# Attention stages: encoder rows staged in the normalised-input buffer, with the matching waits, and the ScalarE order within a slot

A Trainium2 kernel in raw Bass, reviewed for correctness before it was run.

## The reference

~~~python
import numpy as np
import jax
import jax.numpy as jnp
def _softmax(x, axis=-1):
    return jax.nn.softmax(x, axis=axis)
def _gelu(x):
    return jax.nn.gelu(x, approximate=True)
def _silu(x):
    return jax.nn.silu(x)
def _sigmoid(x):
    return jax.nn.sigmoid(x)
def _layernorm(x, axis=-1, eps=1e-05):
    m = jnp.mean(x, axis=axis, keepdims=True)
    v = jnp.var(x, axis=axis, keepdims=True)
    return (x - m) / jnp.sqrt(v + eps)
def _scatter_add(tgt, idx, src, axis=0):
    return tgt.at[idx].add(src)
def _segment_sum(src, seg, n):
    return jax.ops.segment_sum(src, seg, n)
kernel_name = 'mk_xattn_seq_d2_seqx_r4_e066d5'
def setup_inputs(seed: int=0):
    np.random.seed(seed)
    _w = jnp.asarray
    def _rec_inputs():
        import jax
        import jax.numpy as jnp
        _rk = jax.random.key(seed)
        x = -0.0002928 + 1 * jax.random.normal(jax.random.fold_in(_rk, 1), (8, 256, 512), jnp.float32)
        _lenS = 256 - jax.random.randint(jax.random.fold_in(_rk, 7), (8,), 0, max(1, 256 // 4) + 1, jnp.int32)
        _lenS2 = 256 - jax.random.randint(jax.random.fold_in(_rk, 8), (8,), 0, max(1, 256 // 4) + 1, jnp.int32)
        _ctx_2048P = jax.random.normal(jax.random.fold_in(_rk, 11), (8, 16, 512), jnp.float32)
        _ctx_2048c = jax.random.dirichlet(jax.random.fold_in(_rk, 511), 0.3 * jnp.ones((16,), jnp.float32), (8, 256))
        _ctx_2048t = jnp.einsum('bsk,bkd->bsd', _ctx_2048c, _ctx_2048P)
        _ctx_2048t = _ctx_2048t * jax.lax.rsqrt(jnp.mean(jnp.square(_ctx_2048t)) + 1e-12) * 0.953939
        ctx_2048 = -1.39393e-06 + 0.999914 * (_ctx_2048t + 0.3 * jax.random.normal(jax.random.fold_in(_rk, 611), (8, 256, 512), jnp.float32))
        _validS = jnp.arange(256)[None, :] < _lenS[:, None]
        _validS2 = jnp.arange(256)[None, :] < _lenS2[:, None]
        _causal = jnp.tril(jnp.ones((256, 256), dtype=bool))
        mask_1x1xSxS2_fc1 = jnp.where(jnp.broadcast_to(_validS2[0:1, None, None, :], (1, 1, 256, 256)), 1.0, 0.0).astype(jnp.float32)
        mask_Bx1xSxS2_ff1 = jnp.where(jnp.ones((8, 1, 256, 256), dtype=bool), 1.0, 0.0).astype(jnp.float32)
        mask_Bx1xSxS2_ff0 = jnp.where(jnp.ones((8, 1, 256, 256), dtype=bool), 0.0, -1000000000.0).astype(jnp.float32)
        return (x, ctx_2048, mask_1x1xSxS2_fc1, mask_Bx1xSxS2_ff1, mask_Bx1xSxS2_ff0)
    x, ctx_2048, mask_1x1xSxS2_fc1, mask_Bx1xSxS2_ff1, mask_Bx1xSxS2_ff0 = _rec_inputs()
    def _L0_xattn_setup():
        import jax, jax.numpy as jnp
        import numpy as np
        H = 512
        NH = 16
        HD = H // NH
        EPS = 1e-05
        def gelu(x):
            return 0.5 * x * (1.0 + jnp.tanh(0.7978845608028654 * x * (1.0 + 0.044715 * x * x)))
        def layernorm(x, scale, bias):
            m = jnp.mean(x, axis=-1, keepdims=True)
            v = jnp.mean(jnp.square(x - m), axis=-1, keepdims=True)
            return (x - m) * jax.lax.rsqrt(v + EPS) * scale + bias
        def split_heads(x):
            b, s, _ = x.shape
            return x.reshape(b, s, NH, HD).transpose(0, 2, 1, 3)
        def merge_heads(x):
            b, nh, s, hd = x.shape
            return x.transpose(0, 2, 1, 3).reshape(b, s, nh * hd)
        def attention(q, k, v, mask):
            scores = jnp.einsum('bhqd,bhkd->bhqk', q, k) / jnp.sqrt(jnp.float32(HD))
            scores = scores * mask - 10000.0 * (1.0 - mask)
            probs = jax.nn.softmax(scores, axis=-1)
            return jnp.einsum('bhqk,bhkd->bhqd', probs, v)
        key = jax.random.key(seed)
        ks = jax.random.split(key, 16)
        b, s, t = (2, 256, 256)
        w = lambda k, i, o: jax.random.normal(k, (i, o), jnp.float32) * 0.02
        inp = {'hidden_states': jax.random.normal(ks[0], (b, s, H), jnp.float32), 'encoder_states': jax.random.normal(ks[1], (b, t, H), jnp.float32), 'ltor_mask': jnp.tril(jnp.ones((1, 1, s, s), jnp.float32)), 'cross_mask': jnp.ones((b, 1, s, t), jnp.float32), 'ln1_s': jnp.ones((H,), jnp.float32), 'ln1_b': jnp.zeros((H,), jnp.float32), 'w_qkv': w(ks[2], H, 3 * H), 'b_qkv': jnp.zeros((3 * H,), jnp.float32), 'w_ao': w(ks[3], H, H), 'b_ao': jnp.zeros((H,), jnp.float32), 'ln2_s': jnp.ones((H,), jnp.float32), 'ln2_b': jnp.zeros((H,), jnp.float32), 'w_q': w(ks[4], H, H), 'b_q': jnp.zeros((H,), jnp.float32), 'w_kv': w(ks[5], H, 2 * H), 'b_kv': jnp.zeros((2 * H,), jnp.float32), 'w_co': w(ks[6], H, H), 'b_co': jnp.zeros((H,), jnp.float32), 'ln3_s': jnp.ones((H,), jnp.float32), 'ln3_b': jnp.zeros((H,), jnp.float32), 'w1': w(ks[7], H, 4 * H), 'b1': jnp.zeros((4 * H,), jnp.float32), 'w2': w(ks[8], 4 * H, H), 'b2': jnp.zeros((H,), jnp.float32)}
        return inp
    _L0_xattn_all = _L0_xattn_setup()
    _L0_xattn_in = {k: v for k, v in _L0_xattn_all.items() if k in ('ln1_s', 'ln1_b', 'w_qkv', 'b_qkv', 'w_ao', 'b_ao', 'ln2_s', 'ln2_b', 'w_q', 'b_q', 'w_kv', 'b_kv', 'w_co', 'b_co', 'ln3_s', 'ln3_b', 'w1', 'b1', 'w2', 'b2')}
    del _L0_xattn_all
    def _L1_xattn_setup():
        import jax, jax.numpy as jnp
        import numpy as np
        H = 512
        NH = 32
        KVH = 8
        HD = H // NH
        GROUPS = NH // KVH
        EPS = 1e-06
        B, L, S = (4, 256, 256)
        def _gqa_forward(hidden_state, encoder_hidden_state, encoder_attention_mask, Wq, bq, Wk, bk, Wv, bv, Wo, bo, gamma, beta):
            b, l, _ = hidden_state.shape
            s = encoder_hidden_state.shape[1]
            q = hidden_state @ Wq + bq
            k = encoder_hidden_state @ Wk + bk
            v = encoder_hidden_state @ Wv + bv
            q = q.reshape(b, l, KVH, GROUPS, HD).transpose(0, 2, 3, 1, 4)
            k = k.reshape(b, s, KVH, HD).transpose(0, 2, 1, 3)
            v = v.reshape(b, s, KVH, HD).transpose(0, 2, 1, 3)
            scale = 1.0 / jnp.sqrt(jnp.asarray(HD, q.dtype))
            scores = jnp.einsum('bkgld,bksd->bkgls', q, k) * scale
            scores = scores + encoder_attention_mask[:, :, None, :, :]
            attn = jax.nn.softmax(scores, axis=-1)
            out = jnp.einsum('bkgls,bksd->bkgld', attn, v)
            out = out.transpose(0, 3, 1, 2, 4).reshape(b, l, H)
            out = out @ Wo + bo
            x = out + hidden_state
            mu = jnp.mean(x, axis=-1, keepdims=True)
            var = jnp.var(x, axis=-1, keepdims=True)
            return (x - mu) * jax.lax.rsqrt(var + EPS) * gamma + beta
        key = jax.random.key(seed)
        ks = jax.random.split(key, 12)
        sd = 0.02
        return {'hidden_state': jax.random.normal(ks[0], (B, L, H), jnp.float32), 'encoder_hidden_state': jax.random.normal(ks[1], (B, S, H), jnp.float32), 'encoder_attention_mask': jnp.zeros((B, 1, L, S), jnp.float32), 'Wq': jax.random.normal(ks[2], (H, H), jnp.float32) * sd, 'bq': jnp.zeros((H,), jnp.float32), 'Wk': jax.random.normal(ks[3], (H, KVH * HD), jnp.float32) * sd, 'bk': jnp.zeros((KVH * HD,), jnp.float32), 'Wv': jax.random.normal(ks[4], (H, KVH * HD), jnp.float32) * sd, 'bv': jnp.zeros((KVH * HD,), jnp.float32), 'Wo': jax.random.normal(ks[5], (H, H), jnp.float32) * sd, 'bo': jnp.zeros((H,), jnp.float32), 'gamma': jnp.ones((H,), jnp.float32), 'beta': jnp.zeros((H,), jnp.float32)}
    _L1_xattn_all = _L1_xattn_setup()
    _L1_xattn_in = {k: v for k, v in _L1_xattn_all.items() if k in ('Wq', 'bq', 'Wk', 'bk', 'Wv', 'bv', 'Wo', 'bo', 'gamma', 'beta')}
    del _L1_xattn_all
    return {'x': x, 'ctx_2048': ctx_2048, 'mask_1x1xSxS2_fc1': mask_1x1xSxS2_fc1, 'mask_Bx1xSxS2_ff1': mask_Bx1xSxS2_ff1, 'mask_Bx1xSxS2_ff0': mask_Bx1xSxS2_ff0, 'L0_xattn_ln1_s': _L0_xattn_in['ln1_s'], 'L0_xattn_ln1_b': _L0_xattn_in['ln1_b'], 'L0_xattn_w_qkv': _L0_xattn_in['w_qkv'], 'L0_xattn_b_qkv': _L0_xattn_in['b_qkv'], 'L0_xattn_w_ao': _L0_xattn_in['w_ao'], 'L0_xattn_b_ao': _L0_xattn_in['b_ao'], 'L0_xattn_ln2_s': _L0_xattn_in['ln2_s'], 'L0_xattn_ln2_b': _L0_xattn_in['ln2_b'], 'L0_xattn_w_q': _L0_xattn_in['w_q'], 'L0_xattn_b_q': _L0_xattn_in['b_q'], 'L0_xattn_w_kv': _L0_xattn_in['w_kv'], 'L0_xattn_b_kv': _L0_xattn_in['b_kv'], 'L0_xattn_w_co': _L0_xattn_in['w_co'], 'L0_xattn_b_co': _L0_xattn_in['b_co'], 'L0_xattn_ln3_s': _L0_xattn_in['ln3_s'], 'L0_xattn_ln3_b': _L0_xattn_in['ln3_b'], 'L0_xattn_w1': _L0_xattn_in['w1'], 'L0_xattn_b1': _L0_xattn_in['b1'], 'L0_xattn_w2': _L0_xattn_in['w2'], 'L0_xattn_b2': _L0_xattn_in['b2'], 'L1_xattn_Wq': _L1_xattn_in['Wq'], 'L1_xattn_bq': _L1_xattn_in['bq'], 'L1_xattn_Wk': _L1_xattn_in['Wk'], 'L1_xattn_bk': _L1_xattn_in['bk'], 'L1_xattn_Wv': _L1_xattn_in['Wv'], 'L1_xattn_bv': _L1_xattn_in['bv'], 'L1_xattn_Wo': _L1_xattn_in['Wo'], 'L1_xattn_bo': _L1_xattn_in['bo'], 'L1_xattn_gamma': _L1_xattn_in['gamma'], 'L1_xattn_beta': _L1_xattn_in['beta']}
def reference(x, ctx_2048, mask_1x1xSxS2_fc1, mask_Bx1xSxS2_ff1, mask_Bx1xSxS2_ff0, L0_xattn_ln1_s, L0_xattn_ln1_b, L0_xattn_w_qkv, L0_xattn_b_qkv, L0_xattn_w_ao, L0_xattn_b_ao, L0_xattn_ln2_s, L0_xattn_ln2_b, L0_xattn_w_q, L0_xattn_b_q, L0_xattn_w_kv, L0_xattn_b_kv, L0_xattn_w_co, L0_xattn_b_co, L0_xattn_ln3_s, L0_xattn_ln3_b, L0_xattn_w1, L0_xattn_b1, L0_xattn_w2, L0_xattn_b2, L1_xattn_Wq, L1_xattn_bq, L1_xattn_Wk, L1_xattn_bk, L1_xattn_Wv, L1_xattn_bv, L1_xattn_Wo, L1_xattn_bo, L1_xattn_gamma, L1_xattn_beta):
    import jax
    import jax.numpy as jnp
    def _L0_xattn_ref(hidden_states, encoder_states, ltor_mask, cross_mask, ln1_s, ln1_b, w_qkv, b_qkv, w_ao, b_ao, ln2_s, ln2_b, w_q, b_q, w_kv, b_kv, w_co, b_co, ln3_s, ln3_b, w1, b1, w2, b2):
        import jax, jax.numpy as jnp
        import numpy as np
        H = 512
        NH = 16
        HD = H // NH
        EPS = 1e-05
        def gelu(x):
            return 0.5 * x * (1.0 + jnp.tanh(0.7978845608028654 * x * (1.0 + 0.044715 * x * x)))
        def layernorm(x, scale, bias):
            m = jnp.mean(x, axis=-1, keepdims=True)
            v = jnp.mean(jnp.square(x - m), axis=-1, keepdims=True)
            return (x - m) * jax.lax.rsqrt(v + EPS) * scale + bias
        def split_heads(x):
            b, s, _ = x.shape
            return x.reshape(b, s, NH, HD).transpose(0, 2, 1, 3)
        def merge_heads(x):
            b, nh, s, hd = x.shape
            return x.transpose(0, 2, 1, 3).reshape(b, s, nh * hd)
        def attention(q, k, v, mask):
            scores = jnp.einsum('bhqd,bhkd->bhqk', q, k) / jnp.sqrt(jnp.float32(HD))
            scores = scores * mask - 10000.0 * (1.0 - mask)
            probs = jax.nn.softmax(scores, axis=-1)
            return jnp.einsum('bhqk,bhkd->bhqd', probs, v)
        ln_out = layernorm(hidden_states, ln1_s, ln1_b)
        qkv = ln_out @ w_qkv + b_qkv
        q, k, v = jnp.split(qkv, 3, axis=-1)
        ctx = merge_heads(attention(split_heads(q), split_heads(k), split_heads(v), ltor_mask))
        attn_out = ctx @ w_ao + b_ao
        x = hidden_states + attn_out
        ln_out = layernorm(x, ln2_s, ln2_b)
        q = ln_out @ w_q + b_q
        kv = encoder_states @ w_kv + b_kv
        k, v = jnp.split(kv, 2, axis=-1)
        ctx = merge_heads(attention(split_heads(q), split_heads(k), split_heads(v), cross_mask))
        cross_out = ctx @ w_co + b_co
        x = x + cross_out
        ln_out = layernorm(x, ln3_s, ln3_b)
        mlp_out = gelu(ln_out @ w1 + b1) @ w2 + b2
        return x + mlp_out
    def _L1_xattn_ref(hidden_state, encoder_hidden_state, encoder_attention_mask, Wq, bq, Wk, bk, Wv, bv, Wo, bo, gamma, beta):
        import jax, jax.numpy as jnp
        import numpy as np
        H = 512
        NH = 32
        KVH = 8
        HD = H // NH
        GROUPS = NH // KVH
        EPS = 1e-06
        B, L, S = (4, 256, 256)
        def _gqa_forward(hidden_state, encoder_hidden_state, encoder_attention_mask, Wq, bq, Wk, bk, Wv, bv, Wo, bo, gamma, beta):
            b, l, _ = hidden_state.shape
            s = encoder_hidden_state.shape[1]
            q = hidden_state @ Wq + bq
            k = encoder_hidden_state @ Wk + bk
            v = encoder_hidden_state @ Wv + bv
            q = q.reshape(b, l, KVH, GROUPS, HD).transpose(0, 2, 3, 1, 4)
            k = k.reshape(b, s, KVH, HD).transpose(0, 2, 1, 3)
            v = v.reshape(b, s, KVH, HD).transpose(0, 2, 1, 3)
            scale = 1.0 / jnp.sqrt(jnp.asarray(HD, q.dtype))
            scores = jnp.einsum('bkgld,bksd->bkgls', q, k) * scale
            scores = scores + encoder_attention_mask[:, :, None, :, :]
            attn = jax.nn.softmax(scores, axis=-1)
            out = jnp.einsum('bkgls,bksd->bkgld', attn, v)
            out = out.transpose(0, 3, 1, 2, 4).reshape(b, l, H)
            out = out @ Wo + bo
            x = out + hidden_state
            mu = jnp.mean(x, axis=-1, keepdims=True)
            var = jnp.var(x, axis=-1, keepdims=True)
            return (x - mu) * jax.lax.rsqrt(var + EPS) * gamma + beta
        return _gqa_forward(hidden_state, encoder_hidden_state, encoder_attention_mask, Wq, bq, Wk, bk, Wv, bv, Wo, bo, gamma, beta)
    x = _L0_xattn_ref(x, ctx_2048, mask_1x1xSxS2_fc1, mask_Bx1xSxS2_ff1, L0_xattn_ln1_s, L0_xattn_ln1_b, L0_xattn_w_qkv, L0_xattn_b_qkv, L0_xattn_w_ao, L0_xattn_b_ao, L0_xattn_ln2_s, L0_xattn_ln2_b, L0_xattn_w_q, L0_xattn_b_q, L0_xattn_w_kv, L0_xattn_b_kv, L0_xattn_w_co, L0_xattn_b_co, L0_xattn_ln3_s, L0_xattn_ln3_b, L0_xattn_w1, L0_xattn_b1, L0_xattn_w2, L0_xattn_b2)
    x = _L1_xattn_ref(x, ctx_2048, mask_Bx1xSxS2_ff0, L1_xattn_Wq, L1_xattn_bq, L1_xattn_Wk, L1_xattn_bk, L1_xattn_Wv, L1_xattn_bv, L1_xattn_Wo, L1_xattn_bo, L1_xattn_gamma, L1_xattn_beta)
    return x
_drawn_inputs = setup_inputs
def setup_inputs(seed=0):
    import zlib
    import numpy as np
    out = dict(_drawn_inputs(seed))
    spreads = {'L0_xattn_ln1_s': (1.0, 0.6),
     'L0_xattn_ln1_b': (0.0, 0.4),
     'L0_xattn_b_qkv': (0.0, 0.1),
     'L0_xattn_b_ao': (0.0, 0.1),
     'L0_xattn_ln2_s': (1.0, 0.6),
     'L0_xattn_ln2_b': (0.0, 0.8),
     'L0_xattn_b_q': (0.0, 2.0),
     'L0_xattn_b_kv': (0.0, 0.1),
     'L0_xattn_b_co': (0.0, 0.1),
     'L0_xattn_ln3_s': (1.0, 0.2),
     'L0_xattn_ln3_b': (0.0, 0.327),
     'L0_xattn_b1': (0.0, 0.1),
     'L0_xattn_b2': (0.0, 0.1),
     'L1_xattn_bq': (0.0, 0.8),
     'L1_xattn_bk': (0.0, 2.0),
     'L1_xattn_bv': (0.0, 0.1),
     'L1_xattn_bo': (0.0, 0.1),
     'L1_xattn_gamma': (1.0, 0.2),
     'L1_xattn_beta': (0.0, 0.1)}
    factors = {'L0_xattn_w_q': 7.436, 'L1_xattn_Wq': 7.532, 'L1_xattn_Wk': 7.344}
    for name, (base, spread) in spreads.items():
        noise = np.random.default_rng([zlib.crc32(name.encode()), seed]).standard_normal(out[name].shape)
        drawn = base * np.exp(spread * noise) if base else spread * noise
        out[name] = jnp.asarray(drawn.astype(out[name].dtype))
    for name, factor in factors.items():
        out[name] = (out[name] * factor).astype(out[name].dtype)
    return out
~~~

## The kernel before

This version passed the check below.

Parts that the change does not touch are left out, as marked.

~~~python
from collections import namedtuple
from contextlib import ExitStack, contextmanager
import concourse.bass as bass
import numpy as np
from concourse import mybir
F32 = mybir.dt.float32
F32R = mybir.dt.float32r
ALU = mybir.AluOpType
ACT = mybir.ActivationFunctionType
P = 128
BATCHES, TOKENS, D = 8, 256, 512
TOK = TOKENS // P
KT = D // P
TILES = BATCHES * TOK
GROUPS = D // P
QUAD = 4
ROWS = 32
STAGED = 4
BIG = 3.0e38
GELU_C, GELU_A = 0.7978845608028654, 0.044715
def at(batch, per, extra=0):
    r, k = batch
    return r * (2 * per) + (k * per + extra)
def wait(eng, sem, value):
    if not isinstance(value, int) or value > 0:
        eng.wait_ge(sem, value)
def passed(eng, sem, value, count):
    wait(eng, sem, value)
    if not isinstance(value, int):
        eng.sem_inc(count, 1)
def nxt(batch):
    return batch[0], batch[1] + 1
def prv(batch):
    return batch[0], batch[1] - 1
def over_batches(eng, step):
# ... lines 36 to 42 left out
def semaphores(nc, ctx, stage, names, **sets):
    sems = {name: ctx.enter_context(nc.semaphore(f"{stage}_{name}")) for name in names.split()}
    return namedtuple("Signals", [*sems, *sets])(**sems, **sets)
def passes(nc, out, stationary, moving, first, last):
    (sh, sl), (mh, ml) = stationary, moving
    nc.tensor.matmul(out, sh, mh, start=first, stop=False)
    nc.tensor.matmul(out, sh, ml, start=False, stop=False)
    return nc.tensor.matmul(out, sl, mh, start=False, stop=last)
def chunks_of(w, high, low, rows, at_col, scale=None):
    n = w.shape[1]
    for k in range(rows // P):
        for c in range(0, n, 512):
            m = min(512, n - c)
            yield (w[k * P:(k + 1) * P, c:c + m], high[:, k, at_col + c:at_col + c + m],
                   low[:, k, at_col + c:at_col + c + m], scale)
def load_chunks(sp, chunks, ring, s, start=0, end=None):
    for n, (src, _, _, _) in list(enumerate(chunks))[start:end]:
        wait(sp, s.w_split, n - STAGED + 1)
        sp.dma_start(ring[:, n % STAGED, 0:src.shape[1]], src).then_inc(s.w_in[n % STAGED], 16)
def landed(ring, n, shape):
    chunk = ring[:, n % STAGED, 0:int(np.prod(shape[1:]))]
    return chunk if len(shape) == 2 else chunk.rearrange("p (g c) -> p g c", g=shape[1])
def high_chunks(nc, act, chunks, ring, s, start=0, end=None):
    for n, (src, high, _, scale) in list(enumerate(chunks))[start:end]:
        act.wait_ge(s.w_in[n % STAGED], 16 * (n // STAGED + 1))
        nc.scalar.activation(high, landed(ring, n, high.shape), ACT.Copy,
                             scale=1.0 if scale is None else scale).then_inc(s.w_high, 1)
def low_chunks(nc, dve, chunks, ring, s, start=0, end=None):
    for n, (src, high, low, scale) in list(enumerate(chunks))[start:end]:
        dve.wait_ge(s.w_high, n + 1)
        nc.vector.scalar_tensor_tensor(out=low, in0=landed(ring, n, high.shape),
                                       scalar=1.0 if scale is None else scale, in1=high.bitcast(F32),
                                       op0=ALU.mult, op1=ALU.subtract).then_inc(s.w_split, 1)
def row_of(vector, n):
    return vector.rearrange("(a n) -> a n", a=1).broadcast_to([P, n])
def attention_stage(nc, ctx, name, shared, out, *, q_src, weights, biases, norm, mask, mask_kind,
                    enc, heads, kv_heads, first_stage=False):
    x, mean, rstd, stats, ident, banks = (shared[n] for n in ("x", "mean", "rstd", "stats", "ident", "banks"))
    HD = D // heads
    KVD = kv_heads * HD
    REP = heads // kv_heads
    K = 3 * ROWS
    NU = heads
    NQ = NU // QUAD
    PER_GROUP = P // HD
    CLASSES = P // ROWS
    HALF = NU // 2
    QPG = PER_GROUP // QUAD
    QS = -1.0 / float(np.sqrt(HD))
    multiply = mask_kind != "added"
    mask_bufs = 1 if mask_kind == "shared" else 2
    small = HD < 32
    LAG, PROBS = (4, 8) if small else (3, 4)
    TAIL = LAG + 3
    def sb(n, shape, dt=F32):
        return ctx.enter_context(nc.sbuf_tensor(f"{name}_{n}", shape, dt))
    q_w, k_w, v_w, o_w = weights
    q_b, k_b, v_b, o_b = biases
    cols = {"q": 0, "k": D, "o": 2 * D, "v": 3 * D}
    NC = 3 * D + KVD
    w_hi, w_lo = sb("w_hi", [P, KT, NC], F32R), sb("w_lo", [P, KT, NC], F32R)
    xn = sb("xn", [P, TOK, D])
    enc_in = sb("enc_in", [P, D]) if enc is not None else None
    xt_hi, xt_lo = sb("xt_hi", [P, KT, TOKENS], F32R), sb("xt_lo", [P, KT, TOKENS], F32R)
    part_slots = 4 if small else 2
    part_hi, part_lo = (sb(n, [P, part_slots, 2, TOKENS], F32R) for n in ("part_hi", "part_lo"))
    q_stack, k_stack = (sb(n, [K, D // ROWS, TOKENS], F32R) for n in ("q_stack", "k_stack"))
    value = sb("value", [P, 2, TOK, kv_heads, 3 * HD]) if small else sb("value", [P, 2, TOK, D])
    masks = sb("masks", [P, mask_bufs, TOK, TOKENS])
    offset = sb("offset", [P, mask_bufs, TOK, TOKENS]) if multiply else masks
    prob = sb("prob", [P, PROBS, TOK, TOKENS])
    ring = prob[:, :, :, :].rearrange("p s t n -> p s (t n)")
    neg_max, sums, inv = (sb(n, [P, PROBS, TOK]) for n in ("neg_max", "sums", "inv"))
    prob_t = sb("prob_t", [P, 2 * QUAD, TOK, TOKENS])
    ctx_hi, ctx_lo = sb("ctx_hi", [P, GROUPS, TOKENS], F32R), sb("ctx_lo", [P, GROUPS, TOKENS], F32R)
    q_bias, k_bias = sb("q_bias", [P, GROUPS]), sb("k_bias", [P, GROUPS])
    v_bias, o_bias = sb("v_bias", [P, KVD]), sb("o_bias", [P, D])
    if norm:
        n_scale, n_bias = sb("n_scale", [P, D]), sb("n_bias", [P, D])
    score_bank, pt_bank = banks[0:2], banks[2:4]
    ctx_bank, proj_bank = [banks[4], banks[7]], banks[5:7]
    def out_bank(t):
        return proj_bank[(out_at + t) % 2][:, :]
    w_in = [ctx.enter_context(nc.semaphore(f"{name}_w_in{i}")) for i in range(STAGED)]
    stacked = {}
    s = semaphores(nc, ctx, name, """
        const_in w_high w_split x_in neg_bias value_zero stats_in std_in rstd_in
        normed scaled affine enc_loaded mask_loaded offset_in
        proj_done high_done proj_free scores_done masked k_bias_zero weight_zero maxed exp_done inv_done prob_done
        turned pt_even pt_odd pv_done ctx_high ctx_split out_done x_biased out_added stats_done
        sp_passed pool_passed dve_passed""", w_in=w_in, stacked=stacked)
    if small:
        table = [("turn_x", 0, 3, 3, None), ("turn_x", 1, 4, 4, None), ("q", 0, 6, 7, 0), ("q", 1, 8, 9, 1),
                 ("turn_enc", 0, 10, 10, None), ("turn_enc", 1, 12, 12, None), ("k", 0, 17, 19, 2),
                 ("k", 1, 21, 23, 3), ("v", 0, 24, 25, None), ("v", 1, 26, 27, None)]
        out_slots, out_at, ctx_slots = (12, 13, 14, 15), 6, (17, 21, 29, 37)
    elif enc is not None:
        table = [("turn_x", 0, 3, 3, None), ("turn_x", 1, 4, 4, None), ("q", 0, 5, 6, 0), ("q", 1, 7, 8, 1),
                 ("turn_enc", 0, 9, 9, None), ("turn_enc", 1, 9, 9, None), ("k", 0, 10, 11, 0),
                 ("k", 1, 14, 15, 0), ("v", 0, 16, 17, None), ("v", 1, 17, 18, None)]
        out_slots, out_at, ctx_slots = (11, 12, 12, 13), 7, (14, 15, 17, 20)
    else:
        table = [("turn_x", 0, 3, 3, None), ("turn_x", 1, 4, 4, None), ("k", 0, 5, 6, 0), ("q", 0, 7, 8, 1),
                 ("k", 1, 12, 13, 0), ("q", 1, 14, 15, 1), ("v", 0, 16, 17, None), ("v", 1, 17, 18, None)]
        out_slots, out_at, ctx_slots = (9, 10, 11, 12), 4, (13, 14, 16, 20)
    uses = [u[:2] for u in table]
    halves = [u[2:4] for u in table]
    part_slot = {u[:2]: u[4] for u in table if u[4] is not None}
    NP = len(uses)
    left_at = [u[3] + (0 if "turn" in u[0] else 1) for u in table]
    assert all(a <= b for a, b in zip(left_at, left_at[1:])) and left_at[-1] <= left_at[0] + NU
    assert NP % 2 == 0
    index = {u: j for j, u in enumerate(uses)}
    highs = [u for u in uses if u[0] != "v"]
    NH = len(highs)
    parts = [u for u in uses if u[0] in "qk"]
    order = sorted(parts, key=lambda u: (u[1], index[u]))
    stacked.update({u: ctx.enter_context(nc.semaphore(f"{name}_stacked_{u[0]}{u[1]}")) for u in parts})
    N_DMA = 3 * CLASSES
    N_CONST = 7 if small else 6 if norm else 4
# ... lines 163 to 171 left out
    def evacuated_at(t, b, project, finish):
        late = [(j, b) for j in range(NP) if left_at[j] == t + NU and finish]
        return late + [(j, nxt(b)) for j in range(NP) if left_at[j] == t and project]
    def unit_at(t, lag, b, attend, finish):
        if t >= lag:
            return [(t - lag, b)] if attend else []
        return [(t - lag + NU, prv(b))] if finish else []
    def head_of(u):
        if not small:
            return u
        g, r = divmod(u, PER_GROUP)
# ... lines 183 to 186 left out
    for key in key_order:
        chunk_start[key] = len(chunks)
        if small and key == "k":
            for k in range(KT):
                views = [part[:, k, D:2 * D].rearrange("p (g c) -> p g c", g=kv_heads) for part in (w_hi, w_lo)]
                for c in (0, 3 * HD):
                    chunks.append((k_w[k * P:(k + 1) * P, :], views[0][:, :, c:c + HD], views[1][:, :, c:c + HD], None))
        else:
            chunks += list(chunks_of(w_of[key], w_hi, w_lo, D, cols[key], QS if key == "q" else None))
        chunk_end[key] = len(chunks)
    split_before = {0: [key_order[0]]}
    for key, nxt_key in zip(key_order, key_order[1:]):
        split_before.setdefault(index[(key, 0)], []).append(nxt_key)
    def w_part(key, k, a, b):
        c = cols[key]
        return w_hi[:, k, c + a:c + b], w_lo[:, k, c + a:c + b]
    block = ctx.enter_context(nc.Block())
    @block.sync
    def _(sp):
        small_in = [(q_bias[:, :], q_b.rearrange("(j p) -> p j", p=P)),
                    (v_bias[:, :], row_of(v_b, KVD)), (o_bias[:, :], row_of(o_b, D))]
        if small:
            sp.wait_ge(s.k_bias_zero, 1)
            for half in range(2):
                for c in (0, 3 * HD):
                    small_in.append((k_bias[64 * half + c:64 * half + c + HD, :],
                                     k_b.rearrange("(j g d) -> g d j", g=2, d=HD)[half]))
        else:
            small_in.append((k_bias[:, :], k_b.rearrange("(j p) -> p j", p=P)))
        if norm:
            small_in += [(n_scale[:, :], row_of(norm[0], D)), (n_bias[:, :], row_of(norm[1], D))]
        if first_stage:
            for b in range(BATCHES):
                sp.dma_start(x[:, TOK * b:TOK * (b + 1), :],
                             shared["x_dram"][b].rearrange("(t p) d -> p t d", p=P)).then_inc(s.x_in, 16)
        for dst, src in small_in:
            sp.dma_start(dst, src, allow_slow_non_contiguous=True).then_inc(s.const_in, 16)
        def load_enc(b, t):
            rows = enc.rearrange("b (t p) d -> (b t) p d", p=P)
            n = at(b, TOK, t)
            src = rows[n] if isinstance(n, int) else rows[bass.ds(n, 1)].rearrange("a p d -> (a p) d")
            sp.dma_start(enc_in[:, :], src).then_inc(s.enc_loaded, 16)
        def load_mask(b):
            n = at(b, 1)
            src = mask[0:1] if mask_kind == "shared" else mask[bass.ds(n, 1)] if not isinstance(n, int) else mask[n:n + 1]
            sp.dma_start(masks[:, b[1] % mask_bufs, :, :],
                         src.rearrange("a b (t p) n -> p (a b t) n", p=P)).then_inc(s.mask_loaded, 16)
        def stack(u, p):
            passed(sp, s.proj_free, at(p, NP, index[u] + 1), s.sp_passed)
            passed(sp, s.scores_done, at(prv(p), NU, (u[1] + 1) * HALF), s.sp_passed)
            stack_of = q_stack if u[0] == "q" else k_stack
            for r in range(CLASSES):
                for part in range(3):
                    low = part == (1 if u[0] == "q" else 2)
                    src = (part_lo if low else part_hi)[r * ROWS:(r + 1) * ROWS, part_slot[u], :, :]
                    g = 2 * CLASSES * u[1] + r
                    dst = stack_of[part * ROWS:(part + 1) * ROWS, g:g + CLASSES + 1:CLASSES, :]
                    sp.dma_start(dst.bitcast(F32), src.bitcast(F32)).then_inc(s.stacked[u], 16)
        def step(b, attend, project, finish):
            if not project:
                return
            p = nxt(b)
            if not attend:
                load_mask(p)
                if enc is not None:
                    load_enc(p, 0)
                load_chunks(sp, chunks, ring, s, 0, chunk_end[key_order[1]])
                if enc is not None:
                    sp.wait_ge(s.proj_done, index[("turn_enc", 0)] + 1)
                    load_enc(p, 1)
                load_chunks(sp, chunks, ring, s, chunk_end[key_order[1]], None)
                for u in order:
                    stack(u, p)
                return
            if enc is not None:
                passed(sp, s.proj_done, at(prv(p), NP, index[("turn_enc", 1)] + 1), s.sp_passed)
                load_enc(p, 0)
            if mask_kind != "shared":
                passed(sp, s.maxed, at(b, NU, 0), s.sp_passed)
                load_mask(p)
            if enc is not None:
                passed(sp, s.proj_done, at(p, NP, index[("turn_enc", 0)] + 1), s.sp_passed)
                load_enc(p, 1)
            for u in order:
                stack(u, p)
        over_batches(sp, step)
    @block.gpsimd
    def _(pool):
        if first_stage:
            nc.gpsimd.memset(ident[:, :], 0.0).then_inc(shared["ident_in"], 1)
            pool.wait_ge(shared["ident_in"], 1)
            nc.gpsimd.affine_select(out=ident[:, :], in_=ident[:, :], compare_op=ALU.not_equal, fill=1.0,
                                    base=0, pattern=[[-1, P]], channel_multiplier=1).then_inc(shared["ident_in"], 1)
        if small:
            nc.gpsimd.memset(k_bias[:, :], 0.0).then_inc(s.k_bias_zero, 1)
            nc.gpsimd.memset(w_hi[:, :, D:2 * D].bitcast(F32), 0.0).then_inc(s.weight_zero, 1)
            nc.gpsimd.memset(w_lo[:, :, D:2 * D].bitcast(F32), 0.0).then_inc(s.weight_zero, 1)
            nc.gpsimd.memset(value[:, :, :, :, :], 0.0).then_inc(s.value_zero, 1)
        pool.wait_ge(s.const_in, 16 * N_CONST)
        nc.gpsimd.tensor_scalar(q_bias[:, :], q_bias[:, :], QS, None, ALU.mult).then_inc(s.neg_bias, 1)
        def affine(p, i):
            t = i // 2
            if i % 2 == 0:
                pool.wait_ge(s.normed, at(p, TOK, t + 1))
                nc.gpsimd.tensor_tensor(xn[:, t, :], xn[:, t, :], n_scale[:, :], ALU.mult).then_inc(s.scaled, 1)
            else:
                pool.wait_ge(s.scaled, at(p, TOK, t + 1))
                nc.gpsimd.tensor_tensor(xn[:, t, :], xn[:, t, :], n_bias[:, :], ALU.add).then_inc(s.affine, 1)
        def offsets(p):
            buf = p[1] % mask_bufs
# ... lines 297 to 301 left out
        def bias_x(b):
            wait(pool, s.normed, at(b, TOK, TOK))
            for t in range(TOK):
                tile = x[:, bass.ds(at(b, TOK, t), 1), :] if not isinstance(at(b, 1), int) else x[:, at(b, TOK, t):at(b, TOK, t) + 1, :]
                nc.gpsimd.tensor_tensor(tile, tile, o_bias[:, :].rearrange("p (a d) -> p a d", a=1),
                                        ALU.add).then_inc(s.x_biased, 1)
        def step(b, attend, project, finish):
            p = nxt(b)
            if not attend and project:
                if norm:
                    for i in range(2 * TOK):
# ... lines 313 to 328 left out
    def _(act):
# ... lines 330 to 336 left out
        def high(j, p):
            u = uses[j]
            bank = proj_bank[j % 2]
            act.wait_ge(s.proj_done, at(p, NP, j + 1))
            if u[0] in ("turn_x", "turn_enc"):
                nc.scalar.activation(xt_hi[:, :, u[1] * P:(u[1] + 1) * P], bank[:, :].rearrange("p (k t) -> p k t", k=KT),
                                     ACT.Copy).then_inc(s.high_done, 1)
                return
            slot = part_slot[u]
            same = [v for v in parts if part_slot[v] == slot]
            v = same[same.index(u) - 1]
            wait(act, s.stacked[v], at(p if index[v] < index[u] else prv(p), 16 * N_DMA, 16 * N_DMA))
            bias = q_bias if u[0] == "q" else k_bias
            for m in range(2):
# ... lines 351 to 353 left out
        def evacuate(u, b):
            act.wait_ge(s.turned, at(b, NU, u + 1))
            if u % QUAD < 2:
                wait(act, s.pv_done, at(b, NQ, u // QUAD - 1))
            nc.scalar.activation(prob_t[:, u % (2 * QUAD), :, :].rearrange("p t n -> p (t n)"), pt_bank[u % 2][:, :],
                                 ACT.Copy).then_inc(s.pt_odd if u % 2 else s.pt_even, 1)
        def exponentials(u, b):
            act.wait_ge(s.maxed, at(b, NU, u + 1))
            for h in range(TOK):
                pr = prob[:, u % PROBS, h, :]
                ins = nc.scalar.activation(pr, pr, ACT.Exp, bias=neg_max[:, u % PROBS, h:h + 1], scale=-1.0,
                                           accum_out=sums[:, u % PROBS, h:h + 1])
            ins.then_inc(s.exp_done, 1)
        def context_high(g, b):
            act.wait_ge(s.pv_done, at(b, NQ, (g + 1) * QPG))
            wait(act, s.out_done, at(b, TOK))
            nc.scalar.activation(ctx_hi[:, g, :], ctx_bank[g % 2][:, 0:TOKENS], ACT.Copy).then_inc(s.ctx_high, 1)
        def step(b, attend, project, finish):
            if not attend and project:
                for j in range(NP):
                    for key in split_before.get(j, [])[1 if j == 0 else 0:]:
                        high_chunks(nc, act, chunks, ring, s, chunk_start[key], chunk_end[key])
                    if uses[j] in highs:
                        high(j, nxt(b))
                return
            for t in range(NU if attend else TAIL):
                for u, ub in unit_at(t, LAG, b, attend, finish):
                    if not small or u % 2 == 0:
                        evacuate(u, ub)
                if attend:
                    exponentials(t, b)
                for j, p in evacuated_at(t, b, project, finish and attend):
                    if uses[j] in highs:
                        high(j, p)
                for g in range(GROUPS):
                    for gb in in_slot(t, ctx_slots[g], b, attend, finish):
                        context_high(g, gb)
        over_batches(act, step)
    @block.tensor
    def _(pe):
        if first_stage:
            pe.wait_ge(shared["ident_in"], 2)
        def project_use(j, half, p):
            u = uses[j]
            bank = proj_bank[j % 2]
            if half == 0:
                wait(pe, s.proj_free, at(p, NP, j - 1))
                if out_at <= j < out_at + TOK:
                    wait(pe, s.out_added, at(prv(prv(p)), TOK, j - out_at + 1))
            if u[0] in ("turn_x", "turn_enc"):
                if half == 1:
                    return
                t = u[1]
                if u[0] == "turn_x":
                    pe.wait_ge(s.affine if norm else s.normed, at(p, TOK, t + 1))
                    src = xn[:, t, :]
                else:
                    pe.wait_ge(s.enc_loaded, at(p, 16 * TOK, 16 * (t + 1)))
                    src = enc_in[:, :]
                for k in range(KT):
                    ins = nc.tensor.transpose(bank[:, k * P:(k + 1) * P], src[:, k * P:(k + 1) * P], ident[:, :])
                ins.then_inc(s.proj_done, 1)
                return
            if half == 0:
                turned = index[("turn_enc" if enc is not None and u[0] in "kv" else "turn_x", 1)]
                pe.wait_ge(s.proj_free, at(p, NP, turned + 1))
                if isinstance(p[0], int) and p == (0, 0):
                    pe.wait_ge(s.w_split, chunk_end[u[0]])
            if u[0] == "v":
                for k in range(half * KT // 2, (half + 1) * KT // 2):
                    rows = xt_hi[:, k, u[1] * P:(u[1] + 1) * P], xt_lo[:, k, u[1] * P:(u[1] + 1) * P]
                    ins = passes(nc, bank[:, 0:KVD], rows, w_part("v", k, 0, KVD), k == 0, k == KT - 1)
            else:
                c = (2 * u[1] + half) * P
                for k in range(KT):
                    ins = passes(nc, bank[:, half * TOKENS:(half + 1) * TOKENS], w_part(u[0], k, c, c + P),
                                 (xt_hi[:, k, :], xt_lo[:, k, :]), k == 0, k == KT - 1)
            if half == 1:
                ins.then_inc(s.proj_done, 1)
        def scores(u, b):
            h = head_of(u)
            wait(pe, s.masked if multiply else s.maxed, at(b, NU, u - 1))
            if u % HALF == 0:
                for key in "qk":
                    pe.wait_ge(s.stacked[(key, u // HALF)], at(b, 16 * N_DMA, 16 * N_DMA))
            q_group = h * HD // ROWS
# ... lines 440 to 445 left out
        def turn(u, b):
            pe.wait_ge(s.prob_done, at(b, NU, u + 1))
            wait(pe, s.pt_odd if u % 2 else s.pt_even, at(b, NU // 2, u // 2))
            for kt in range(TOK):
                for t in range(TOK):
# ... lines 451 to 453 left out
        def times_values(q, b):
# ... lines 455 to 457 left out
            if q == 0:
                last_v = max(index[u] for u in uses if u[0] == "v")
                pe.wait_ge(s.proj_free, at(b, NP, last_v + 1))
            if q % QPG == 0:
                wait(pe, s.ctx_split, at(b, GROUPS, g - 1))
            first, last = q % QPG == 0, q % QPG == QPG - 1
            for kt in range(TOK):
                for i in range(QUAD):
# ... lines 466 to 475 left out
        def project_out(t, half, b, p, projecting):
            if half == 0:
                if t == 0:
                    pe.wait_ge(s.ctx_split, at(b, GROUPS, GROUPS))
                    if not projecting:
                        pe.wait_ge(s.proj_free, NP * BATCHES)
                if projecting:
                    pe.wait_ge(s.proj_free, at(p, NP, out_at - 1 + t))
                else:
                    wait(pe, s.out_added, at(b, TOK, t + 1 - TOK))
            for k in range(half * KT // 2, (half + 1) * KT // 2):
                rows = ctx_hi[:, k, t * P:(t + 1) * P], ctx_lo[:, k, t * P:(t + 1) * P]
# ... lines 488 to 490 left out
        def step(b, attend, project, finish):
            if not attend and project:
                for j in range(NP):
                    for half in range(2):
                        project_use(j, half, nxt(b))
                pe.wait_ge(s.w_split, len(chunks))
                return
            for t in range(NU if attend else TAIL):
# ... lines 499 to 505 left out
                for i, slot in enumerate(out_slots):
                    if slot == t and finish and attend:
                        project_out(i // 2, i % 2, prv(b), nxt(b), project)
                for j, half, p in halves_at(t, b, project, finish and attend):
                    project_use(j, half, p)
            if not attend:
                for i in range(2 * TOK):
                    project_out(i // 2, i % 2, prv(b), None, False)
        over_batches(pe, step)
    @block.vector
    def _(dve):
        if norm:
            if first_stage:
                for i in range(TILES):
                    if i % TOK == 0:
                        dve.wait_ge(s.x_in, 16 * BATCHES)
                    nc.vector.bn_stats(stats[:, i, :], x[:, i, :]).then_inc(s.stats_done, 1)
                dve.wait_ge(s.stats_done, TILES)
            aggregate(nc, shared, 1e-5).then_inc(s.stats_in, 1)
        low_chunks(nc, dve, chunks, ring, s, 0, chunk_end[key_order[0]])
        if norm:
            dve.wait_ge(s.std_in, 1)
            nc.vector.reciprocal(rstd[:, :], rstd[:, :]).then_inc(s.rstd_in, 1)
            dve.wait_ge(s.rstd_in, 1)
        dve.wait_ge(s.const_in, 16 * N_CONST)
        dve.wait_ge(s.neg_bias, 1)
        if small:
            dve.wait_ge(s.value_zero, 1)
        def tile_of(arr, n):
            return arr[:, n:n + 1] if isinstance(n, int) else arr[:, bass.ds(n, 1)]
        def normalise(t, p):
            wait(dve, s.proj_done, at(prv(p), NP, index[("turn_x", 1)] + 1))
            n = at(p, TOK, t)
            src = x[:, n:n + 1, :] if isinstance(n, int) else x[:, bass.ds(n, 1), :]
            dst = xn[:, t:t + 1, :]
            if norm:
                ins = nc.vector.tensor_scalar(dst, src, tile_of(mean, n), tile_of(rstd, n), ALU.subtract, ALU.mult)
            else:
                ins = nc.vector.tensor_copy(dst, src)
            ins.then_inc(s.normed, 1)
        def low(j, p):
            u = uses[j]
            bank = proj_bank[j % 2]
            if u[0] == "v":
                dve.wait_ge(s.proj_done, at(p, NP, j + 1))
                if small:
                    ins = nc.vector.tensor_tensor(value[:, p[1] % 2, u[1], :, HD:2 * HD],
                                                  bank[:, 0:KVD].rearrange("p (h d) -> p h d", d=HD),
                                                  v_bias[:, :].rearrange("p (h d) -> p h d", d=HD), ALU.add)
                else:
                    ins = nc.vector.tensor_tensor(value[:, p[1] % 2, u[1], :], bank[:, :], v_bias[:, :], ALU.add)
                ins.then_inc(s.proj_free, 1)
                return
            dve.wait_ge(s.high_done, at(p, NH, highs.index(u) + 1))
            if u[0] in ("turn_x", "turn_enc"):
                c = slice(u[1] * P, (u[1] + 1) * P)
                nc.vector.tensor_tensor(xt_lo[:, :, c], bank[:, :].rearrange("p (k t) -> p k t", k=KT),
                                        xt_hi[:, :, c].bitcast(F32), ALU.subtract).then_inc(s.proj_free, 1)
                return
# ... lines 565 to 598 left out
        def evacuate(u, b):
            dve.wait_ge(s.turned, at(b, NU, u + 1))
            if u % QUAD < 2:
                wait(dve, s.pv_done, at(b, NQ, u // QUAD - 1))
            nc.vector.tensor_copy(prob_t[:, u % (2 * QUAD), :, :].rearrange("p t n -> p (t n)"),
                                  pt_bank[1][:, :]).then_inc(s.pt_odd, 1)
# ... lines 605 to 608 left out
        def step(b, attend, project, finish):
# ... lines 610 to 617 left out
            for t in range(NU if attend else TAIL):
                if attend:
                    dve.wait_ge(s.scores_done, at(b, NU, t + 1))
                    wait(dve, s.turned, at(b, NU, t + 1 - PROBS))
                    if t == 0:
                        dve.wait_ge(s.offset_in, 1 if mask_kind == "shared" else at(b, 1, 1))
# ... lines 624 to 662 left out
def mlp_stage(nc, ctx, shared, w1, b1, w2, b2, norm):
    x, mean, rstd, stats, ident, banks = (shared[n] for n in ("x", "mean", "rstd", "stats", "ident", "banks"))
    F = w1.shape[1]
    FT = F // P
    PAIRS = FT // 2
    HELD = 4
    def sb(n, shape, dt=F32):
        return ctx.enter_context(nc.sbuf_tensor(f"mlp_{n}", shape, dt))
# ... lines 671 to 680 left out
    s = semaphores(nc, ctx, "mlp", """
        const_in w_high w_split stats_in std_in rstd_in normed scaled affine turned high_done turn_split
        hid_done lin_done poly_done inner_done tanh_done gelu_done hid_high hid_split part_done
        x_biased out_added stats_done""",
                   w_in=[ctx.enter_context(nc.semaphore(f"mlp_w_in{i}")) for i in range(STAGED)])
# ... lines 686 to 694 left out
    @block.sync
    def _(sp):
        for dst, src in ((b1_col[:, :], b1.rearrange("(j p) -> p j", p=P)), (b2_row[:, :], row_of(b2, D)),
                         (n_scale[:, :], row_of(norm[0], D)), (n_bias[:, :], row_of(norm[1], D))):
            sp.dma_start(dst, src, allow_slow_non_contiguous=True).then_inc(s.const_in, 16)
        load_chunks(sp, chunks, ring, s)
    @block.gpsimd
    def _(pool):
        pool.wait_ge(s.const_in, 64)
        def step(b, work, prepare):
            p = nxt(b)
            if prepare:
                for t in range(TOK):
                    pool.wait_ge(s.normed, at(p, TOK, t + 1))
                    nc.gpsimd.tensor_tensor(xn[:, t, :], xn[:, t, :], n_scale[:, :], ALU.mult).then_inc(s.scaled, 1)
                for t in range(TOK):
                    pool.wait_ge(s.scaled, at(p, TOK, t + 1))
                    nc.gpsimd.tensor_tensor(xn[:, t, :], xn[:, t, :], n_bias[:, :], ALU.add).then_inc(s.affine, 1)
                for t in range(TOK):
                    n = at(p, TOK, t)
# ... lines 715 to 719 left out
    def _(act):
# ... lines 721 to 731 left out
        def step(b, work, prepare):
            p = nxt(b)
            if work:
                for n in range(PAIRS + 1):
                    if n < PAIRS:
                        act.wait_ge(s.hid_done, at(b, PAIRS, n + 1))
                        wait(act, s.hid_split, at(b, PAIRS, n - 1))
                        bank = hid_bank[n % 4]
                        for m in range(2):
# ... lines 741 to 752 left out
    def _(pe):
        pe.wait_ge(s.w_split, len(chunks))
        def hidden(n, b):
            wait(pe, s.lin_done, at(b, PAIRS, n - 3))
            if n == 0:
                pe.wait_ge(s.turn_split, at(b, 2, 2))
# ... lines 759 to 765 left out
        def out_part(n, b):
            pe.wait_ge(s.hid_split, at(b, PAIRS, n + 1))
            if n == 0:
                wait(pe, s.out_added, at(b, TOK))
            for t in range(TOK):
                for m in range(2):
# ... lines 772 to 776 left out
        def turn(i, p):
            wait(pe, s.turn_split, at(p, 2, i - 1))
            if i == 0:
                pe.wait_ge(s.affine, at(p, TOK, TOK))
# ... lines 781 to 800 left out
    def _(dve):
# ... lines 802 to 812 left out
        def gelu(n, b):
            u = lin[:, n % 2, :]
            dve.wait_ge(s.tanh_done, at(b, PAIRS, n + 1))
            nc.vector.scalar_tensor_tensor(out=u, in0=act_in[:, n % 2, :], scalar=1.0, in1=u, op0=ALU.add,
                                           op1=ALU.mult).then_inc(s.gelu_done, 1)
            wait(dve, s.part_done, at(b, PAIRS, n + 1 - HELD))
            dve.wait_ge(s.gelu_done, at(b, PAIRS, n + 1))
            nc.vector.tensor_copy(hid_hi[:, n % HELD, :], u).then_inc(s.hid_high, 1)
# ... lines 821 to 825 left out
        def normalise(t, p):
            wait(dve, s.turned, at(p, 2))
            n = at(p, TOK, t)
            src = x[:, n:n + 1, :] if isinstance(n, int) else x[:, bass.ds(n, 1), :]
# ... lines 830 to 857 left out
def last_norm(nc, ctx, shared, gamma, beta, out):
    x, mean, rstd = shared["x"], shared["mean"], shared["rstd"]
    scale = ctx.enter_context(nc.sbuf_tensor("last_scale", [P, D], F32))
    bias = ctx.enter_context(nc.sbuf_tensor("last_bias", [P, D], F32))
    s = semaphores(nc, ctx, "last", "const_in stats_in std_in rstd_in normed scaled shifted stored")
    block = ctx.enter_context(nc.Block())
    @block.sync
    def _(sp):
        sp.dma_start(scale[:, :], row_of(gamma, D)).then_inc(s.const_in, 16)
        sp.dma_start(bias[:, :], row_of(beta, D)).then_inc(s.const_in, 16)
        for i in range(TILES):
            b, t = divmod(i, TOK)
            sp.wait_ge(s.shifted, i + 1)
            sp.dma_start(out[b, t * P:(t + 1) * P, :], x[:, i, :]).then_inc(s.stored, 16)
        sp.wait_ge(s.stored, 16 * TILES)
    @block.scalar
    def _(act):
# ... lines 875 to 912 left out
def build(nc, a, out):
    with ExitStack() as ctx:
        shared = {"x_dram": a["x"]}
        for n, shape in (("x", [P, TILES, D]), ("mean", [P, TILES]), ("rstd", [P, TILES]),
                         ("stats", [P, TILES, 6]), ("moments", [P, TILES, 2]), ("ident", [P, P])):
            shared[n] = ctx.enter_context(nc.sbuf_tensor(n, shape, F32))
        shared["banks"] = [ctx.enter_context(nc.psum_tensor(f"bank{i}", [P, 512], F32)) for i in range(8)]
        shared["ident_in"] = ctx.enter_context(nc.semaphore("ident_in"))
        shared["moments_done"] = ctx.enter_context(nc.semaphore("moments_done"))
# ... lines 922 to 947 left out
def kernel(**inputs):
# ... lines 949 to 954 left out
    for name, value in inputs.items():
        a = _np.ascontiguousarray(value)
        arrays[f"in_{name}"] = a
        args[name] = nc.dram_tensor(f"in_{name}", a.shape, _mybir.dt.from_np(a.dtype), kind="ExternalInput").ap()
    out = nc.dram_tensor("out_rows", (BATCHES, TOKENS, D), F32, kind="ExternalOutput").ap()
# ... lines 960 to 963 left out
~~~

## The change

The separate `enc_in` tile is dropped to save SBUF. Encoder rows are loaded into `xn[:, t, :]` once the transpose of the normalised row tile t has consumed it, so both encoder tiles can be fetched early instead of one at a time. The next batch's `normalise` now waits for the last encoder transpose. On ScalarE, projection and context evacuations move ahead of the slot's exponentials, so that PSUM banks are released sooner.

~~~diff
--- before.py
+++ after.py
@@ -101,9 +101,8 @@
     cols = {"q": 0, "k": D, "o": 2 * D, "v": 3 * D}
     NC = 3 * D + KVD
     w_hi, w_lo = sb("w_hi", [P, KT, NC], F32R), sb("w_lo", [P, KT, NC], F32R)
     xn = sb("xn", [P, TOK, D])
-    enc_in = sb("enc_in", [P, D]) if enc is not None else None
     xt_hi, xt_lo = sb("xt_hi", [P, KT, TOKENS], F32R), sb("xt_lo", [P, KT, TOKENS], F32R)
     part_slots = 4 if small else 2
     part_hi, part_lo = (sb(n, [P, part_slots, 2, TOKENS], F32R) for n in ("part_hi", "part_lo"))
     q_stack, k_stack = (sb(n, [K, D // ROWS, TOKENS], F32R) for n in ("q_stack", "k_stack"))
@@ -224,9 +223,10 @@
         def load_enc(b, t):
             rows = enc.rearrange("b (t p) d -> (b t) p d", p=P)
             n = at(b, TOK, t)
             src = rows[n] if isinstance(n, int) else rows[bass.ds(n, 1)].rearrange("a p d -> (a p) d")
-            sp.dma_start(enc_in[:, :], src).then_inc(s.enc_loaded, 16)
+            passed(sp, s.proj_done, at(b, NP, index[("turn_x", t)] + 1), s.sp_passed)
+            sp.dma_start(xn[:, t, :], src).then_inc(s.enc_loaded, 16)
         def load_mask(b):
             n = at(b, 1)
             src = mask[0:1] if mask_kind == "shared" else mask[bass.ds(n, 1)] if not isinstance(n, int) else mask[n:n + 1]
             sp.dma_start(masks[:, b[1] % mask_bufs, :, :],
@@ -247,27 +247,22 @@
                 return
             p = nxt(b)
             if not attend:
                 load_mask(p)
-                if enc is not None:
-                    load_enc(p, 0)
                 load_chunks(sp, chunks, ring, s, 0, chunk_end[key_order[1]])
                 if enc is not None:
-                    sp.wait_ge(s.proj_done, index[("turn_enc", 0)] + 1)
-                    load_enc(p, 1)
+                    for t in range(TOK):
+                        load_enc(p, t)
                 load_chunks(sp, chunks, ring, s, chunk_end[key_order[1]], None)
                 for u in order:
                     stack(u, p)
                 return
-            if enc is not None:
-                passed(sp, s.proj_done, at(prv(p), NP, index[("turn_enc", 1)] + 1), s.sp_passed)
-                load_enc(p, 0)
             if mask_kind != "shared":
                 passed(sp, s.maxed, at(b, NU, 0), s.sp_passed)
                 load_mask(p)
             if enc is not None:
-                passed(sp, s.proj_done, at(p, NP, index[("turn_enc", 0)] + 1), s.sp_passed)
-                load_enc(p, 1)
+                for t in range(TOK):
+                    load_enc(p, t)
             for u in order:
                 stack(u, p)
         over_batches(sp, step)
     @block.gpsimd
@@ -379,16 +374,16 @@
             for t in range(NU if attend else TAIL):
                 for u, ub in unit_at(t, LAG, b, attend, finish):
                     if not small or u % 2 == 0:
                         evacuate(u, ub)
-                if attend:
-                    exponentials(t, b)
                 for j, p in evacuated_at(t, b, project, finish and attend):
                     if uses[j] in highs:
                         high(j, p)
                 for g in range(GROUPS):
                     for gb in in_slot(t, ctx_slots[g], b, attend, finish):
                         context_high(g, gb)
+                if attend:
+                    exponentials(t, b)
         over_batches(act, step)
     @block.tensor
     def _(pe):
         if first_stage:
@@ -408,9 +403,9 @@
                     pe.wait_ge(s.affine if norm else s.normed, at(p, TOK, t + 1))
                     src = xn[:, t, :]
                 else:
                     pe.wait_ge(s.enc_loaded, at(p, 16 * TOK, 16 * (t + 1)))
-                    src = enc_in[:, :]
+                    src = xn[:, t, :]
                 for k in range(KT):
                     ins = nc.tensor.transpose(bank[:, k * P:(k + 1) * P], src[:, k * P:(k + 1) * P], ident[:, :])
                 ins.then_inc(s.proj_done, 1)
                 return
@@ -533,9 +528,10 @@
             dve.wait_ge(s.value_zero, 1)
         def tile_of(arr, n):
             return arr[:, n:n + 1] if isinstance(n, int) else arr[:, bass.ds(n, 1)]
         def normalise(t, p):
-            wait(dve, s.proj_done, at(prv(p), NP, index[("turn_x", 1)] + 1))
+            last = index[("turn_x" if enc is None else "turn_enc", 1)]
+            wait(dve, s.proj_done, at(prv(p), NP, last + 1))
             n = at(p, TOK, t)
             src = x[:, n:n + 1, :] if isinstance(n, int) else x[:, bass.ds(n, 1), :]
             dst = xn[:, t:t + 1, :]
             if norm:
~~~

## The check

The check is the build for the chip, then a run in the instruction-level simulator with its race detector on. The run must end, and the outputs must be finite and agree with the reference within bounds. The ways it can end:

A. it passes
B. a data race: two accesses to the same memory (SBUF, PSUM or DRAM) that nothing orders, a PSUM bank conflict among them
C. a semaphore race: a wait that different increments can meet, or an increment or clear that is not ordered with a wait and can change what the wait sees
D. deadlock or hang: instructions wait on each other for ever, whether the build finds the cycle, the simulator stops, or the run times out
E. NaN or inf turns up in an output or on the way
F. wrong values: finite, but they differ from the reference by more than the check allows
G. a read of memory that was never written or still holds another tile's data, or an access out of bounds
H. the build refuses the kernel: no space, an operand or instruction that the hardware rules do not allow, or a check of the builder such as low-precision accumulation
I. the chip stops the program with an error

## The review, before the run

**`xn` as a shared buffer.** The order per tile is DVE `normalise`, Pool `affine` (norm stages), PE `turn_x`, SP DMA, PE `turn_enc`, then the next `normalise`.
- DMA after `turn_x`: `passed(sp, s.proj_done, at(b, NP, index[("turn_x", t)] + 1), ...)` gives counts 1 and 2 plus 10 per batch. Only PE increments `proj_done`, in program order, so this is safe.
- Next `normalise` after `turn_enc`: `last` is 5, so batch 0 waits for -10+6 = -4, which is skipped. Batch 1 waits for 6, which covers both encoder transposes. Safe.
- Pool's writes are covered because `turn_x` waits on `affine`, or on `normed` where there is no norm.

**`enc_loaded`, the least trusted place.** Both DMAs of a batch add 16 to this one semaphore. PE waits `pe.wait_ge(s.enc_loaded, at(p, 16 * TOK, 16 * (t + 1)))`, which is 16 and then 32 in batch 0.

Before the change, `load_enc(p, 1)` waited for `index[("turn_enc", 0)] + 1` = 5 on `proj_done`. The second DMA therefore could not start until the first wait had passed and tile 0 had been read. The single `enc_in` buffer forced that order.

Now the second DMA waits only for `turn_x` 1, count 2. `turn_enc` 0 is use 4, after both q projections. In the prologue SP issues `load_enc(p, 0)` and `load_enc(p, 1)` almost back to back, after the chunk loads. Nothing makes the second wait for the first to land, or for PE to pass its wait for 16.

Sixteen can then be 16 from tile 0, 16 from tile 1, or 8 of each. The Trainium skill's DMA page ("DMA: Bandwidth & Descriptors") says that DMA completion is not FIFO per issuing engine, and that a threshold shared by two in-flight DMAs can pass before the first has landed. `turn_enc` 0 may read `xn[:, 0, :]` while its rows are still arriving. The wait for 32 is sound, but it comes too late for tile 0.

Elsewhere the kernel avoids this pattern. `w_in` has one semaphore per ring slot, `stacked` has one per use and is waited at its full count, and `const_in` and `x_in` are waited only at totals. The same hazard recurs every batch: in the 32-head stage the loads are released at slots 3 and 4, and the wait for tile 0 stands at slot 10.

**Prologue progress.** SP loads through `chunk_end[key_order[1]]` before the encoder. Those chunks are split before the first q use is evacuated, and neither that nor `turn_x` needs encoder data. No cycle was found.

**Loop progress.** `load_mask` waits only for the previous batch's `maxed`. The encoder loads need only the current slots 3 and 4. `stack` still follows them in the same order, and its wait has become easier to reach.

**ScalarE order.** The tightest case is the 16-head encoder table at slot 9. `high(turn_enc1)` needs PE, which needs `proj_free` of q1, which needs DVE's `low(q1)` in slot 9. This would close a cycle only if DVE waited for exponential 9 before that `low`. The probability work appears to run at least one slot behind, but those DVE lines are not shown, so a small chance of deadlock remains. `context_high` needs earlier `pv_done` and `out_done` counts, which do not depend on the exponential of its own slot.

**PSUM banks.** Use j still takes `proj_bank[j % 2]` behind `proj_free` at j-1. Unchanged.

**Shapes, space, numerics.** `xn[:, t, :]` is [128, 512] F32, like the old tile. SBUF use falls, the arithmetic is unchanged, and no never-written region is newly read.

Chances: A 10%, B 10%, C 72%, D 4%, E 1%, F 1%, G 1%, H 1%, I 0%.

Forecast: C.

## The result

The version failed with a semaphore race.

~~~text
SemaphoreRace: PE (I-5475) waits for semaphore $165 cross_enc_loaded >= 16, which can be met by SP (I-4067) (incremented it to 16) and also by SP (I-4069) (incremented it to 32): on hardware the wait may pass after either.
~~~

## The repair

A later version passed the same check. Against the failing version:

~~~diff
--- before.py
+++ after.py
@@ -117,25 +117,26 @@
     q_bias, k_bias = sb("q_bias", [P, GROUPS]), sb("k_bias", [P, GROUPS])
     v_bias, o_bias = sb("v_bias", [P, KVD]), sb("o_bias", [P, D])
     if norm:
         n_scale, n_bias = sb("n_scale", [P, D]), sb("n_bias", [P, D])
     score_bank, pt_bank = banks[0:2], banks[2:4]
     ctx_bank, proj_bank = [banks[4], banks[7]], banks[5:7]
     def out_bank(t):
         return proj_bank[(out_at + t) % 2][:, :]
     w_in = [ctx.enter_context(nc.semaphore(f"{name}_w_in{i}")) for i in range(STAGED)]
+    enc_loaded = [ctx.enter_context(nc.semaphore(f"{name}_enc_loaded{t}")) for t in range(TOK)]
     stacked = {}
     s = semaphores(nc, ctx, name, """
         const_in w_high w_split x_in neg_bias value_zero stats_in std_in rstd_in
-        normed scaled affine enc_loaded mask_loaded offset_in
+        normed scaled affine mask_loaded offset_in
         proj_done high_done proj_free scores_done masked k_bias_zero weight_zero maxed exp_done inv_done prob_done
         turned pt_even pt_odd pv_done ctx_high ctx_split out_done x_biased out_added stats_done
-        sp_passed pool_passed dve_passed""", w_in=w_in, stacked=stacked)
+        sp_passed pool_passed dve_passed""", w_in=w_in, enc_loaded=enc_loaded, stacked=stacked)
     if small:
         table = [("turn_x", 0, 3, 3, None), ("turn_x", 1, 4, 4, None), ("q", 0, 6, 7, 0), ("q", 1, 8, 9, 1),
                  ("turn_enc", 0, 10, 10, None), ("turn_enc", 1, 12, 12, None), ("k", 0, 17, 19, 2),
                  ("k", 1, 21, 23, 3), ("v", 0, 24, 25, None), ("v", 1, 26, 27, None)]
         out_slots, out_at, ctx_slots = (12, 13, 14, 15), 6, (17, 21, 29, 37)
     elif enc is not None:
         table = [("turn_x", 0, 3, 3, None), ("turn_x", 1, 4, 4, None), ("q", 0, 5, 6, 0), ("q", 1, 7, 8, 1),
                  ("turn_enc", 0, 9, 9, None), ("turn_enc", 1, 9, 9, None), ("k", 0, 10, 11, 0),
                  ("k", 1, 14, 15, 0), ("v", 0, 16, 17, None), ("v", 1, 17, 18, None)]
@@ -219,19 +220,19 @@
                 sp.dma_start(x[:, TOK * b:TOK * (b + 1), :],
                              shared["x_dram"][b].rearrange("(t p) d -> p t d", p=P)).then_inc(s.x_in, 16)
         for dst, src in small_in:
             sp.dma_start(dst, src, allow_slow_non_contiguous=True).then_inc(s.const_in, 16)
         def load_enc(b, t):
             rows = enc.rearrange("b (t p) d -> (b t) p d", p=P)
             n = at(b, TOK, t)
             src = rows[n] if isinstance(n, int) else rows[bass.ds(n, 1)].rearrange("a p d -> (a p) d")
             passed(sp, s.proj_done, at(b, NP, index[("turn_x", t)] + 1), s.sp_passed)
-            sp.dma_start(xn[:, t, :], src).then_inc(s.enc_loaded, 16)
+            sp.dma_start(xn[:, t, :], src).then_inc(s.enc_loaded[t], 16)
         def load_mask(b):
             n = at(b, 1)
             src = mask[0:1] if mask_kind == "shared" else mask[bass.ds(n, 1)] if not isinstance(n, int) else mask[n:n + 1]
             sp.dma_start(masks[:, b[1] % mask_bufs, :, :],
                          src.rearrange("a b (t p) n -> p (a b t) n", p=P)).then_inc(s.mask_loaded, 16)
         def stack(u, p):
             passed(sp, s.proj_free, at(p, NP, index[u] + 1), s.sp_passed)
             passed(sp, s.scores_done, at(prv(p), NU, (u[1] + 1) * HALF), s.sp_passed)
             stack_of = q_stack if u[0] == "q" else k_stack
@@ -397,19 +398,19 @@
                     wait(pe, s.out_added, at(prv(prv(p)), TOK, j - out_at + 1))
             if u[0] in ("turn_x", "turn_enc"):
                 if half == 1:
                     return
                 t = u[1]
                 if u[0] == "turn_x":
                     pe.wait_ge(s.affine if norm else s.normed, at(p, TOK, t + 1))
                     src = xn[:, t, :]
                 else:
-                    pe.wait_ge(s.enc_loaded, at(p, 16 * TOK, 16 * (t + 1)))
+                    pe.wait_ge(s.enc_loaded[t], at(p, 16, 16))
                     src = xn[:, t, :]
                 for k in range(KT):
                     ins = nc.tensor.transpose(bank[:, k * P:(k + 1) * P], src[:, k * P:(k + 1) * P], ident[:, :])
                 ins.then_inc(s.proj_done, 1)
                 return
             if half == 0:
                 turned = index[("turn_enc" if enc is not None and u[0] in "kv" else "turn_x", 1)]
                 pe.wait_ge(s.proj_free, at(p, NP, turned + 1))
                 if isinstance(p[0], int) and p == (0, 0):
~~~

## Which parts matter

Each of these was run through the same check:

- only the part of the repair at lines 126 to 126 (from `stacked = {}`) of the failing version: failed with a semaphore race, as before

## Why

The fault is one semaphore, `enc_loaded`, that counts two DMAs the change allowed to be in flight together. Both tiles of a batch are loaded by `sp.dma_start(xn[:, t, :], src).then_inc(s.enc_loaded, 16)`. PE tells them apart only by count, in `pe.wait_ge(s.enc_loaded, at(p, 16 * TOK, 16 * (t + 1)))`. With `TOK` = 2 that is 16 for tile 0 and 32 for tile 1 in batch 0, then 48 and 64 in batch 1. A threshold of 16 therefore belongs to batch 0, tile 0.

Before the change a count was enough. In the prologue `load_enc(p, 1)` stood behind `sp.wait_ge(s.proj_done, index[("turn_enc", 0)] + 1)`. In the encoder tables `turn_enc` 0 is use 4, so this waited for 5. PE raises `proj_done` to 5 only after it has passed its wait for 16 and transposed tile 0. When PE stood at that wait, only the first DMA could have been issued.

After the change the second load waits only for `index[("turn_x", t)] + 1`, which is 2 for t = 1. Uses 0 and 1 are the `turn_x` transposes, and uses 2 and 3 are the q projections. SP may therefore issue the second DMA while PE has yet to reach use 4. Nothing on SP ahead of the second DMA waits for the first DMA to land, or for PE to pass its wait for 16.

The message says exactly this. The wait for `cross_enc_loaded >= 16` can be met by the SP instruction that brought the semaphore to 16, and also by the one that brought it to 32. The two numbers, I-4067 and I-4069, lie two apart. That fits the two loads with the second one's `proj_done` wait between them, though the message does not name the instruction between.

The repair makes `enc_loaded` a list with one semaphore per tile. The load increments `s.enc_loaded[t]`, and PE waits with `pe.wait_ge(s.enc_loaded[t], at(p, 16, 16))`, that is 16, 32, 48 and so on for each tile.

Each semaphore now has at most one DMA outstanding. The next batch's load of tile t waits for that batch's `turn_x` t. PE issues that transpose after the earlier batch's `turn_enc` t, so the earlier wait has already passed. This is a cure and not a silencing: tile 0's count can no longer be filled by tile 1's DMA, while both loads may still overlap.

The cure lies in the changed increment and the changed wait together. The new list, the name removed from the string and the `enc_loaded=enc_loaded` argument only carry the semaphores to those two lines. The run of the part at line 126 alone still failed with the same kind of race, so creating the list without using it does not remove the race. The increment and the wait were not run separately.

The `xn` reuse, the later `normalise` wait and the new ScalarE order are untouched by the repair and stand in the version that passed. By themselves they do not produce this failure.

The evidence does not settle whether later batches, or the 32-head stage, would have drawn the same message. They use the same lines, but only one message is shown. Putting back the old wait before `load_enc(p, 1)`, in the prologue and in the loop, should also order the increments, at the cost of the overlap. That is not run.

## On a chip

Yes, it could do harm. The Trainium skill's "DMA: Bandwidth & Descriptors" says that two in-flight DMAs sharing a semaphore can let a wait pass before the earlier one has fully landed, and that stale reads from this were seen on trn2. Here `turn_enc` 0 could transpose rows of `xn[:, 0, :]` that still hold normalised input, giving wrong values without an error; whether the timing of this kernel would show it is not settled.

## The review in hindsight

The review was right and chose C. The deciding step compared the old and new conditions for the second load: "Before the change, `load_enc(p, 1)` waited for `index[("turn_enc", 0)] + 1` = 5 on `proj_done`", against "Now the second DMA waits only for `turn_x` 1, count 2."

It then worked out the thresholds, 16 and 32, and said that "The wait for 32 is sound, but it comes too late for tile 0." The tool named that same wait for 16 and the same two increments.

It closed the memory order of `xn` first, on `proj_done`, and did not take that as proof that the completion count was safe too. The passing repair leaves that `xn` order as it was. Its comparison with `w_in` and `stacked`, which have a semaphore per slot or use, also points to the form the repair took.

## What to carry to other kernels

When a change gives two DMAs separate destinations so that they can overlap, look again at the semaphore they share: the single buffer may have been what kept their increments apart. For every wait below the total, ask whether a later DMA on that semaphore can be issued before the wait has passed. If it can, give each tile or slot its own semaphore, wait for that one's full count, and check that the slot's next DMA cannot be issued before that wait has passed. Creating the semaphores is not enough; both the increment and the wait must use them.
